# A change to a kernel

A Trainium2 kernel in raw Bass. Each change is traced through the code before it is run; then its result is given, and at the end why.

## The inputs

From the reference program:

~~~python
kernel_name = 'mk_flamingo_gated_d1_seqx_r8_c8f56e'
~~~

The reference program's inputs, by name, type and shape:

~~~text
x: float32 [4, 512, 128]
ctx_1024: float32 [4, 77, 128]
g_xattn: float32 [1]
g_ffn: float32 [1]
L0_xattn_Wq: float32 [128, 128]
L0_xattn_bq: float32 [128]
L0_xattn_Wk: float32 [128, 128]
L0_xattn_bk: float32 [128]
L0_xattn_Wv: float32 [128, 128]
L0_xattn_bv: float32 [128]
L0_xattn_Wo: float32 [128, 128]
L0_xattn_bo: float32 [128]
L0_ffn_Wqkv: float32 [6, 128, 3072]
L0_ffn_q_scale: float32 [6, 64]
L0_ffn_k_scale: float32 [6, 64]
L0_ffn_Wo: float32 [6, 1024, 128]
L0_ffn_ln_g: float32 [6, 128]
L0_ffn_ln_b: float32 [6, 128]
L0_ffn_W1: float32 [6, 128, 682]
L0_ffn_b1: float32 [6, 682]
L0_ffn_W2: float32 [6, 341, 128]
L0_ffn_b2: float32 [6, 128]
~~~

## The kernel

This version passes the check below. Parts that the changes do not touch are left out, as marked.

~~~python
from contextlib import ExitStack
import numpy as np
import concourse.bass as bass
from concourse import mybir
F32 = mybir.dt.float32
BF16 = mybir.dt.bfloat16
ALU = mybir.AluOpType
ACT = mybir.ActivationFunctionType
AX = mybir.AxisListType
P = 128
B, N, C = 4, 512, 128
CTX = 77
DEPTH, HEADS, DH, WIN = 6, 16, 64, 32
INNER = HEADS * DH
DFF = 341
TPG = N // P
GROUPS = DEPTH * B
HALVES = 2
UPG = TPG * HALVES
UNITS = GROUPS * UPG
HU = HEADS // HALVES
HP = HU // 2
UW = HU * DH
NW = P // WIN
BLK = [(0, 128), (128, 128), (256, DFF - 256)]
KO = INNER // P
LN_EPS = 1e-5
NORM_MIN = 1e-12
LN_SHIFT = 2.0 ** 16
SLOTS = UNITS + 22
RINGS = 3
HALF = N // 2
VS = 6
def constants():
    f = np.float32
    half = np.arange(0, DH, 2, dtype=f)
# ... lines 37 to 44 left out
    both = lambda a, b: np.concatenate([a, b], 1)
# ... lines 46 to 54 left out
    first = seen & ((np.arange(P)[:, None] >= WIN) | (j >= WIN))
    mask = np.where(np.stack([first, seen], 1), f(0.0), f(-3.0e38)).astype(f)
    return np.ascontiguousarray(rope), ident, np.ascontiguousarray(mask)
def build(nc, x_in, ctx_in, g_xattn, g_ffn, Wq, bq, Wk, bk, Wv, bv, Wo_x, bo, Wqkv, q_scale, k_scale,
          Wo, ln_g, ln_b, W1, b1, W2, b2, rope_in, mats_in, mask_in, out):
    ctx = ExitStack()
    with ctx:
        def sb(name, shape, dt=F32):
            return ctx.enter_context(nc.sbuf_tensor(name, shape, dt))
        def sem(name):
            return ctx.enter_context(nc.semaphore(name))
        QK = [ctx.enter_context(nc.psum_tensor(f"qk_bank{i}", [P, 2 * UW], F32)) for i in range(2)]
        SC_BANK = ctx.enter_context(nc.psum_tensor("sc_bank", [P, UW], F32))
        RING = [ctx.enter_context(nc.psum_tensor(f"ring_bank{i}", [P, UW], F32)) for i in range(RINGS)]
# ... lines 69 to 96 left out
        seed = sb("seed", [P, 2, 2 * HU])
        step = sb("step", [P, 2 * HU])
        rn = sb("rn", [P, 2, 2 * HU])
        shift_back = sb("shift_back", [P, 1])
        norm_min = sb("norm_min", [P, 2 * HU])
        qT = sb("qT", [P, 2, HP, P])
        kB = sb("kB", [P, HALVES * HP, 2, WIN + N])
        vs = sb("vs", [P, VS, 2, HP, DH])
        vw = sb("vw", [P, 2, NW, 2, HP * DH])
        pr = sb("pr", [P, 2, UW])
        pT = sb("pT", [P, 2, HP, P])
        o = sb("o", [P, 2, UW])
        oT = sb("oT", [P, KO, N])
        mx = sb("mx", [P, 2, HU])
        rs = sb("rs", [P, 2, HU])
        rr = sb("rr", [P, 2, HU])
        free = vw[:, :, :, :, :].rearrange("p k w h n -> p (k w h n)")
        def take(start, groups, width):
            return free[:, start:start + groups * width].rearrange("p (a c) -> p a c", c=width)
        wx_in, wxT = take(0, 4, C), take(512, 4, C)
        ctx_sb, vx = take(1024, B, C)[0:CTX], take(1536, B, C)[0:CTX]
        ctxT, kxT = take(2048, B, CTX), take(2560, B, CTX)
        bcol = sb("bcol", [P, 2])
        gcol = sb("gcol", [P, 2])
        tg = sb("tg", [P, 2])
        quad = lambda ap, n=C: ap.rearrange("p (t c) -> p t c", c=n)
        flat = lambda ap: ap.rearrange("p k q -> p (k q)")
        lane0 = [oT[:, b, :] for b in range(B)]
# ... lines 125 to 151 left out
        vw_dma = [sem(f"vw_dma{i}") for i in range(2)]
        cst_ready = sem("cst_ready")
        zero_ready = sem("zero_ready")
        cols_zero = sem("cols_zero")
        w1_pad = sem("w1_pad")
        vw_zero = sem("vw_zero")
# ... lines 158 to 194 left out
        b_xT = sem("b_xT")
        xT_ready = sem("xT_ready")
        ring_made = [sem(f"ring_made{i}") for i in range(RINGS)]
        ring_read = [sem(f"ring_read{i}") for i in range(RINGS)]
# ... lines 199 to 208 left out
        q_turned = sem("q_turned")
        k_turned = sem("k_turned")
        q_summed = sem("q_summed")
        k_summed = sem("k_summed")
        sc_open = sem("sc_open")
        mask_done = sem("mask_done")
        score_mm = sem("score_mm")
        max_done = sem("max_done")
        sub_done = sem("sub_done")
        exp_done = sem("exp_done")
        sum_done = sem("sum_done")
        rec_done = sem("rec_done")
        dsq_done = sem("dsq_done")
# ... lines 222 to 227 left out
        past = lambda count: max(count, 0)
        def heads(ap, d=DH):
            return ap.rearrange("p (h d) -> p h d", d=d)
        def spread(ap, n):
            return ap.unsqueeze(2).to_broadcast([P, ap.shape[1], n])
        def place(u):
            g, s = u // UPG, u % UPG
            return g, g // B, g % B, s // HALVES, s % HALVES
        def vw_count(u):
            return 16 * sum(2 * NW + (2 if v % UPG >= HALVES else 0) for v in range(u % 2, u + 1, 2))
        turns = {}
        def made(name, i):
            turn = turns[name, i]
            return ring_made[turn % RINGS], turn // RINGS + 1
        def evicted(name, i):
            turn = turns[name, i]
            return ring_read[turn % RINGS], turn // RINGS + 1
        block = ctx.enter_context(nc.Block())
        @block.tensor
        def _(pe):
            def warm(n):
                for _ in range(n):
                    pe.matmul(ps[5][:, 0:P], mean_w[:, :], mean_w[:, :], start=True, stop=True)
# ... lines 251 to 315 left out
            def turn(name, i):
                turns[name, i] = len(turns)
                return turns[name, i]
            def queries_keys(u):
                if not 0 <= u < UNITS:
                    return
                g, layer, b, t, half = place(u)
                if u % UPG == 0 and layer == 0:
                    pe.wait_ge(xT_ready, 2 * (b + 1))
                if u == 1:
                    pe.wait_ge(xT_ready, 4)
                if u % UPG == 0 and layer > 0:
                    pe.wait_ge(*evicted("down", g - B))
                if u % (UPG * B) == 0:
                    pe.wait_ge(w_dma, 16 * 2 * (1 + B * layer))
                pe.wait_ge(qn_done, past(u - 1))
                tok = xT[:, b, t * P:(t + 1) * P]
                for i in range(2):
                    cut = i * INNER + half * UW
                    mm = pe.matmul(QK[u % 2][:, i * UW:(i + 1) * UW], tok, wqkv[:, layer % 2, cut:cut + UW],
                                   start=True, stop=True)
                mm.then_inc(qk_mm, 1)
            def values(u):
                if not 0 <= u < UNITS:
                    return
                g, layer, b, t, half = place(u)
                i = turn("v", u)
                if u == 0:
                    pe.wait_ge(xT_ready, 2 * B)
                cut = 2 * INNER + half * UW
                pe.wait_ge(ring_read[i % RINGS], i // RINGS)
                pe.matmul(RING[i % RINGS][:, :], xT[:, b, t * P:(t + 1) * P], wqkv[:, layer % 2, cut:cut + UW],
                          start=True, stop=True).then_inc(ring_made[i % RINGS], 1)
            def transpose_q(u):
                if not 0 <= u < UNITS:
                    return
                i = turn("q", u)
                pe.wait_ge(ring_read[i % RINGS], i // RINGS)
                pe.wait_ge(q_summed, u + 1)
                for k in range(HP):
                    mm = pe.transpose(RING[i % RINGS][:, k * P:(k + 1) * P], turned[:, u % 2, 0, k * P:(k + 1) * P],
                                      ident[:, :])
                mm.then_inc(ring_made[i % RINGS], 1)
            def transpose_k(u):
                if not 0 <= u < UNITS:
                    return
                i = turn("k", u)
                pe.wait_ge(ring_read[i % RINGS], i // RINGS)
                pe.wait_ge(k_summed, u + 1)
                for k in range(HP):
                    mm = pe.transpose(RING[i % RINGS][:, k * P:(k + 1) * P], turned[:, u % 2, 2, k * P:(k + 1) * P],
                                      ident[:, :])
                mm.then_inc(ring_made[i % RINGS], 1)
            def scores(u):
                if not 0 <= u < UNITS:
                    return
                g, layer, b, t, half = place(u)
                pe.wait_ge(mask_done, u + 1)
                pe.wait_ge(*evicted("q", u))
                for k in range(HP):
                    for w in range(NW):
                        c0 = P * t + WIN * w
                        mm = pe.matmul(heads(SC_BANK[WIN * w:WIN * (w + 1), k * P:(k + 1) * P]),
                                       qT[:, u % 2, k, WIN * w:WIN * (w + 1)],
                                       kB[:, HP * half + k, :, c0:c0 + 2 * WIN], start=False, stop=True,
                                       tile_position=(0, WIN * w), skip_group_check=True)
                mm.then_inc(score_mm, 1)
            def transpose_p(u):
                if not 0 <= u < UNITS:
                    return
                i = turn("p", u)
                pe.wait_ge(ring_read[i % RINGS], i // RINGS)
                pe.wait_ge(exp_done, u + 1)
                for k in range(HP):
                    mm = pe.transpose(RING[i % RINGS][:, k * P:(k + 1) * P], pr[:, u % 2, k * P:(k + 1) * P], ident[:, :])
                mm.then_inc(ring_made[i % RINGS], 1)
            def attend(u):
                if not 0 <= u < UNITS:
                    return
                i = turn("pv", u)
                pe.wait_ge(vw_dma[u % 2], vw_count(u))
                pe.wait_ge(ring_read[i % RINGS], i // RINGS)
                pe.wait_ge(*evicted("p", u))
                for k in range(HP):
                    for w in range(NW):
                        mm = pe.matmul(heads(RING[i % RINGS][WIN * w:WIN * (w + 1), k * P:(k + 1) * P]),
                                       pT[:, u % 2, k, WIN * w:WIN * (w + 1)],
                                       vw[:, u % 2, w, :, k * DH:(k + 1) * DH], start=True, stop=True,
                                       tile_position=(0, WIN * w))
                mm.then_inc(ring_made[i % RINGS], 1)
            def transpose_o(u):
                if not 0 <= u < UNITS:
                    return
                i = turn("o", u)
                pe.wait_ge(ring_read[i % RINGS], i // RINGS)
                pe.wait_ge(*evicted("pv", u))
                for k in range(HP):
                    mm = pe.transpose(RING[i % RINGS][:, k * P:(k + 1) * P], o[:, u % 2, k * P:(k + 1) * P], ident[:, :])
                mm.then_inc(ring_made[i % RINGS], 1)
            def project_out(g, h):
                if not 0 <= g < GROUPS:
                    return
                layer = g // B
                i = turn(f"y{h}", g)
                pe.wait_ge(ring_read[i % RINGS], i // RINGS)
                pe.wait_ge(*evicted("o", UPG * g + UPG // 2 * (h + 1) - 1))
                for k in range(KO):
                    mm = pe.matmul(RING[i % RINGS][:, 0:HALF], wo[:, layer % 2, k, :], oT[:, k, HALF * h:HALF * (h + 1)],
                                   start=(k == 0), stop=(k == KO - 1))
                mm.then_inc(ring_made[i % RINGS], 1)
            def fold_bias(g):
                if not 0 <= g < GROUPS or g % B > 0:
# ... lines 428 to 440 left out
            def mean(g):
                if not 0 <= g < GROUPS:
                    return
                i = turn("mean", g)
                pe.wait_ge(ring_read[i % RINGS], i // RINGS)
                pe.wait_ge(*evicted("y1", g))
                pe.matmul(RING[i % RINGS][:, :], mean_w[:, :], xT[:, g % B, 0:N],
                          start=True, stop=True).then_inc(ring_made[i % RINGS], 1)
            def variance(g):
                if not 0 <= g < GROUPS:
                    return
                i = turn("var", g)
                pe.wait_ge(ring_read[i % RINGS], i // RINGS)
                pe.wait_ge(dsq_done, g + 1)
                pe.matmul(RING[i % RINGS][:, :], mean_w[:, :], dsq[:, :],
                          start=True, stop=True).then_inc(ring_made[i % RINGS], 1)
            def up(name, j, g, k):
                if not 0 <= g < GROUPS:
                    return
                i = turn(f"{name}{k}", g)
                pe.wait_ge(ring_read[i % RINGS], i // RINGS)
                pe.wait_ge(xn_done, g + 1)
                pe.matmul(RING[i % RINGS][:, :], w1[:, DFF * j + k * P:DFF * j + (k + 1) * P], xnT[:, :],
                          start=True, stop=True).then_inc(ring_made[i % RINGS], 1)
            def down(g):
                if not 0 <= g < GROUPS:
                    return
                i = turn("down", g)
                pe.wait_ge(w2_dma, 16 * 2 * (g // B + 1))
                pe.wait_ge(ring_read[i % RINGS], i // RINGS)
                pe.wait_ge(*evicted("a1", g))
                for k, (r, m) in enumerate(BLK):
                    mm = pe.matmul(RING[i % RINGS][:, :], w2[0:m, k, :], uT[0:m, k, :],
                                   start=(k == 0), stop=(k == len(BLK) - 1))
                mm.then_inc(ring_made[i % RINGS], 1)
            def transpose_out(g):
                if not GROUPS - B <= g < GROUPS:
                    return
                i = turn("out", g)
                pe.wait_ge(ring_read[i % RINGS], i // RINGS)
                pe.wait_ge(*evicted("down", g))
                for t in range(TPG):
                    mm = pe.transpose(RING[i % RINGS][:, t * P:(t + 1) * P], xnT[:, t * P:(t + 1) * P], ident[:, :])
                mm.then_inc(ring_made[i % RINGS], 1)
            for n in range(SLOTS):
                g, s = n // UPG, n % UPG
                queries_keys(n)
                attend(n - 5)
                values(n)
                transpose_o(n - 6)
                scores(n - 3)
                transpose_p(n - 4)
                if s == 0:
                    mean(g - 2)
                if s == 2:
                    fold_bias(g - 2)
                if s == 3:
# ... lines 498 to 519 left out
        def _(act):
            act.wait_ge(wxT_mm, 1)
            act.activation(wxT[:, :, :].rearrange("p a c -> p (a c)"), ps[6][:, :], ACT.Copy).then_inc(wxT_ev, 1)
            act.wait_ge(ctxT_mm, 1)
            act.activation(ctxT[:, :, :].rearrange("p b s -> p (b s)"), ps[7][:, 0:B * CTX], ACT.Copy).then_inc(ctxT_ev, 1)
            act.wait_ge(cst_ready, 3)
            act.wait_ge(mats_dma, 16 * 2)
            for b in range(B):
                act.wait_ge(a_xnT, b + 1)
                act.activation(xnT_x[b], first_bank[b][:, :], ACT.Copy).then_inc(a_xnTev, 1)
                if b == 0:
                    act.wait_ge(small_dma, 16 * 6)
# ... lines 532 to 541 left out
            for b in range(B):
                act.wait_ge(a_pT, b + 1)
                act.activation(pT_x[b][0:CTX, :], second_bank[b][0:CTX, :], ACT.Copy).then_inc(a_pTev, 1)
            for b in range(B):
                act.wait_ge(a_rT, b + 1)
                act.activation(rT_x[b], second_bank[b][:, :], ACT.Copy).then_inc(a_rTev, 1)
            for b in range(B):
                act.wait_ge(b_xT, b + 1)
                act.activation(xT[0:64, b, 0:N], second_bank[b][0:64, :], ACT.Copy).then_inc(xT_ready, 1)
                act.activation(xT[64:C, b, 1:N + 1], second_bank[b][64:C, :], ACT.Copy).then_inc(xT_ready, 1)
            act.preload_act_table_set("natural_log_exp_and_others")
            act.wait_ge(zero_ready, 2)
            def squares(u):
                if not 0 <= u < UNITS:
                    return
                act.wait_ge(ss_done, u)
                act.wait_ge(qk_mm, u + 1)
                act.activation(sq[:, :], QK[u % 2][:, :], ACT.Square).then_inc(sq_done, 1)
            def copy_v(u):
                if not 0 <= u < UNITS:
                    return
                i = turns["v", u]
                if u >= VS - 2:
                    act.wait_ge(vw_dma[u % 2], vw_count(u - VS + 2))
                act.wait_ge(ring_made[i % RINGS], i // RINGS + 1)
                act.activation(vs[:, u % VS], RING[i % RINGS][:, :].rearrange("p (k h d) -> p h k d", h=2, d=DH),
                               ACT.Copy).then_inc(ring_read[i % RINGS], 1)
            def norm_seed(u):
                if not 0 <= u < UNITS:
                    return
                act.wait_ge(ssm_done, u + 1)
                act.activation(lnn[:, u % 2, :], ssm[:, u % 2, :], ACT.Ln, scale=LN_SHIFT).then_inc(ln_done, 1)
                act.wait_ge(ln_done, u + 1)
                act.activation(seed[:, u % 2, :], lnn[:, u % 2, :], ACT.Exp, bias=shift_back[:, 0:1],
                               scale=-0.5).then_inc(seed_done, 1)
            def copy_qT(u):
                if not 0 <= u < UNITS:
                    return
                i = turns["q", u]
                act.wait_ge(score_mm, past(u - 1))
                act.wait_ge(ring_made[i % RINGS], i // RINGS + 1)
                act.activation(flat(qT[:, u % 2]), RING[i % RINGS][:, :], ACT.Copy).then_inc(ring_read[i % RINGS], 1)
            def copy_kB(u):
                if not 0 <= u < UNITS:
                    return
                g, layer, b, t, half = place(u)
                i = turns["k", u]
                act.wait_ge(ring_made[i % RINGS], i // RINGS + 1)
                for h in range(2):
                    ev = act.activation(kB[64 * h:64 * h + 64, HP * half:HP * half + HP, h, WIN + P * t:WIN + P * t + P],
                                        RING[i % RINGS][64 * h:64 * h + 64, :].rearrange("p (k q) -> p k q", q=P), ACT.Copy)
                ev.then_inc(ring_read[i % RINGS], 1)
            def fill_mask(u):
                if not 0 <= u < UNITS:
                    return
                if u == 0:
                    act.wait_ge(sc_open, 1)
                act.wait_ge(sub_done, u)
                act.activation(heads(SC_BANK[:, :]), mask_f[:, min(u % UPG // HALVES, 1), :].unsqueeze(1).to_broadcast(
                    [P, HU, 2 * WIN]), ACT.Copy).then_inc(mask_done, 1)
            def exponentials(u):
                if not 0 <= u < UNITS:
                    return
                act.wait_ge(sub_done, u + 1)
                act.activation(pr[:, u % 2, :], pr[:, u % 2, :], ACT.Exp).then_inc(exp_done, 1)
            def copy_pT(u):
                if not 0 <= u < UNITS:
                    return
                i = turns["p", u]
                if u >= 2:
                    act.wait_ge(*made("pv", u - 2))
                act.wait_ge(ring_made[i % RINGS], i // RINGS + 1)
                act.activation(flat(pT[:, u % 2]), RING[i % RINGS][:, :], ACT.Copy).then_inc(ring_read[i % RINGS], 1)
            def copy_oT(u):
                if not 0 <= u < UNITS:
                    return
                g, layer, b, t, half = place(u)
                i = turns["o", u]
                if g > 0:
                    act.wait_ge(*made(f"y{t // 2}", g - 1))
                act.wait_ge(ring_made[i % RINGS], i // RINGS + 1)
                act.activation(oT[:, HP * half:HP * half + HP, t * P:(t + 1) * P],
                               RING[i % RINGS][:, :].rearrange("p (k q) -> p k q", q=P),
                               ACT.Copy).then_inc(ring_read[i % RINGS], 1)
            def square_d(g):
                if not 0 <= g < GROUPS:
                    return
                act.wait_ge(*evicted("mean", g))
                act.activation(dsq[:, :], dT[:, :], ACT.Square).then_inc(dsq_done, 1)
            def rstd_seed(g):
                if not 0 <= g < GROUPS:
                    return
                act.wait_ge(*evicted("var", g))
                act.activation(rstd[:, :], dsq[:, :], ACT.Ln).then_inc(f_ln, 1)
                act.wait_ge(f_ln, g + 1)
                act.activation(rstd[:, :], rstd[:, :], ACT.Exp, scale=-0.5).then_inc(f_seeded, 1)
                act.wait_ge(f_seeded, g + 1)
                act.activation(xnT[:, :], rstd[:, :], ACT.Square, scale=0.5 ** 0.5).then_inc(f_half, 1)
            def gelu_table(g):
                if 0 <= g < GROUPS:
                    act.preload_act_table(ACT.Gelu)
            def exp_table(g):
                if 0 <= g < GROUPS:
                    act.preload_act_table_set("natural_log_exp_and_others")
            def gelu(g, k):
                if not 0 <= g < GROUPS:
                    return
                i, m = turns[f"gate{k}", g], BLK[k][1]
                act.wait_ge(*evicted("fold", g - g % B))
                act.wait_ge(ring_made[i % RINGS], i // RINGS + 1)
                act.activation(uT[0:m, k, :], RING[i % RINGS][0:m, :], ACT.Gelu,
                               bias=b1f[0:m, g // B % 2, 3 + k:4 + k]).then_inc(ring_read[i % RINGS], 1)
            for n in range(SLOTS):
                g, s = n // UPG, n % UPG
# ... lines 656 to 662 left out
                copy_oT(n - 6)
                squares(n)
                copy_pT(n - 4)
                if s == 3:
                    gelu(g - 2, 0)
                    gelu(g - 2, 2)
                copy_kB(n - 2)
                if s == 2:
                    rstd_seed(g - 2)
                if s == 3:
                    gelu(g - 2, 1)
                fill_mask(n - 2)
                if s == 3:
# ... lines 676 to 678 left out
        def _(dve):
            dve.memset(minus_half[:, :], -0.5).then_inc(cst_ready, 1)
            dve.memset(shift_back[:, :], 0.5 * float(np.log(LN_SHIFT))).then_inc(cst_ready, 1)
            dve.memset(norm_min[:, :], NORM_MIN ** 2)
            dve.memset(mean_w[:, :], 1.0 / C).then_inc(cst_ready, 1)
            dve.memset(xT[64:C, :, 0:1], 0.0)
            dve.memset(kB[:, 0:2, :, :], 0.0).then_inc(zero_ready, 1)
            def statistics(b, src, stat):
                for t in range(TPG):
                    dve.bn_stats(stats_x[b][:, t, :], src(b, t)).then_inc(stat, 1)
                dve.wait_ge(stat, 2 * TPG * b + TPG)
                for t in range(TPG):
                    dve.bn_aggr(mv_x[b][:, t, :], stats_x[b][:, t, :]).then_inc(stat, 1)
            def normalise(b, src, dst, stat, rst, done):
                dve.wait_ge(rst, 2 * b + 2)
                dve.wait_ge(stat, 2 * TPG * b + 2 * TPG)
                for t in range(TPG):
                    dve.tensor_scalar(dst[b][:, t, :], src(b, t), mv_x[b][:, t, 0:1], rstd_x[b][:, t:t + 1],
                                      ALU.subtract, ALU.mult).then_inc(done, 1)
# ... lines 698 to 707 left out
            for b in range(B):
# ... lines 709 to 711 left out
                dve.wait_ge(a_mx, b + 1)
                dve.tensor_tensor(pr_x[b], sc, spread(mx_x[b], CTX), ALU.subtract).then_inc(a_sub, 1)
            dve.wait_ge(vx_mm, 1)
            dve.tensor_tensor(vx[:, :, :], heads(ps[7][0:CTX, :], C),
# ... lines 716 to 738 left out
            def sum_squares(u):
                if not 0 <= u < UNITS:
                    return
                dve.wait_ge(sq_done, u + 1)
                dve.tensor_reduce(ss[:, :], heads(sq[:, :]), AX.X, ALU.add).then_inc(ss_done, 1)
            def clamp_squares(u):
                if not 0 <= u < UNITS:
                    return
                dve.wait_ge(ss_done, u + 1)
                dve.tensor_tensor(ssm[:, u % 2, :], ss[:, :], norm_min[:, :], ALU.max).then_inc(ssm_done, 1)
            def newton(u):
                if not 0 <= u < UNITS:
                    return
                sd, r = seed[:, u % 2, :], rn[:, u % 2, :]
                dve.wait_ge(seed_done, u + 1)
                dve.scalar_tensor_tensor(out=step[:, :], in0=sd, scalar=-0.5, in1=sd,
                                         op0=ALU.mult, op1=ALU.mult).then_inc(newton_done, 1)
                dve.wait_ge(newton_done, 2 * u + 1)
                dve.tensor_tensor(step[:, :], step[:, :], ssm[:, u % 2, :], ALU.mult).then_inc(newton_done, 1)
                dve.wait_ge(newton_done, 2 * u + 2)
                dve.scalar_tensor_tensor(out=r, in0=step[:, :], scalar=1.5, in1=sd,
                                         op0=ALU.add, op1=ALU.mult).then_inc(rn_done, 1)
            def scale_k(u):
                if not 0 <= u < UNITS:
                    return
                dve.wait_ge(k_turned, past(2 * (u - 1)))
                dve.wait_ge(rn_done, u + 1)
                dve.tensor_tensor(heads(qkn[:, u % 2, UW:]), heads(QK[u % 2][:, UW:]), spread(rn[:, u % 2, HU:], DH),
                                  ALU.mult).then_inc(kn_done, 1)
            def scale_q(u):
                if not 0 <= u < UNITS:
                    return
                dve.wait_ge(q_turned, past(2 * (u - 1)))
                dve.wait_ge(rn_done, u + 1)
                dve.tensor_tensor(heads(qkn[:, u % 2, 0:UW]), heads(QK[u % 2][:, 0:UW]), spread(rn[:, u % 2, 0:HU], DH),
                                  ALU.mult).then_inc(qn_done, 1)
            def maxima(u):
                if not 0 <= u < UNITS:
                    return
                dve.wait_ge(score_mm, u + 1)
                dve.tensor_reduce(mx[:, u % 2, :], heads(SC_BANK[:, :]), AX.X, ALU.max).then_inc(max_done, 1)
            def less_maxima(u):
                if not 0 <= u < UNITS:
                    return
                if u >= 2:
                    dve.wait_ge(*evicted("p", u - 2))
                dve.wait_ge(max_done, u + 1)
                dve.tensor_tensor(heads(pr[:, u % 2, :]), heads(SC_BANK[:, :]), spread(mx[:, u % 2, :], DH),
                                  ALU.subtract).then_inc(sub_done, 1)
            def sum_p(u):
                if not 0 <= u < UNITS:
                    return
                dve.wait_ge(exp_done, u + 1)
                dve.tensor_reduce(rs[:, u % 2, :], heads(pr[:, u % 2, :]), AX.X, ALU.add).then_inc(sum_done, 1)
            def invert_sum(u):
                if not 0 <= u < UNITS:
                    return
                if u >= 2:
                    dve.wait_ge(*evicted("pv", u - 2))
                dve.wait_ge(sum_done, u + 1)
                dve.reciprocal(rr[:, u % 2, :], rs[:, u % 2, :]).then_inc(rec_done, 1)
            def scale_o(u):
                if not 0 <= u < UNITS:
                    return
                if u >= 2:
                    dve.wait_ge(*evicted("o", u - 2))
                i = turns["pv", u]
                dve.wait_ge(rec_done, u + 1)
                dve.wait_ge(ring_made[i % RINGS], i // RINGS + 1)
                dve.tensor_tensor(heads(o[:, u % 2, :]), heads(RING[i % RINGS][:, :]), spread(rr[:, u % 2, :], DH),
                                  ALU.mult).then_inc(ring_read[i % RINGS], 1)
            def add_attention(g, h):
                if not 0 <= g < GROUPS:
                    return
                i = turns[f"y{h}", g]
                low, high = xT[0:64, g % B, HALF * h:HALF * (h + 1)], xT[64:C, g % B, HALF * h + 1:HALF * (h + 1) + 1]
                dve.wait_ge(ring_made[i % RINGS], i // RINGS + 1)
                dve.tensor_tensor(low, low, RING[i % RINGS][0:64, 0:HALF], ALU.add)
                dve.tensor_tensor(high, high, RING[i % RINGS][64:C, 0:HALF], ALU.add).then_inc(ring_read[i % RINGS], 1)
            def add_bias(g):
                if not 0 <= g < GROUPS or g % B > 0:
                    return
                i, layer = turns["fold", g], g // B
                dve.wait_ge(ring_made[i % RINGS], i // RINGS + 1)
                dve.tensor_tensor(b1f[:, layer % 2, :], RING[i % RINGS][:, 0:6], cols[:, layer, 2:8],
                                  ALU.add).then_inc(ring_read[i % RINGS], 1)
            def centre(g):
                if not 0 <= g < GROUPS:
                    return
                i = turns["mean", g]
                dve.wait_ge(ring_made[i % RINGS], i // RINGS + 1)
                dve.tensor_tensor(dT[:, :], RING[i % RINGS][:, :], xT[:, g % B, 0:N],
                                  ALU.subtract).then_inc(ring_read[i % RINGS], 1)
            def add_eps(g):
                if not 0 <= g < GROUPS:
                    return
                i = turns["var", g]
                dve.wait_ge(ring_made[i % RINGS], i // RINGS + 1)
                dve.tensor_scalar(dsq[:, :], RING[i % RINGS][:, :], LN_EPS, None,
                                  ALU.add).then_inc(ring_read[i % RINGS], 1)
            def rstd_newton(g):
                if not 0 <= g < GROUPS:
                    return
                dve.wait_ge(f_half, g + 1)
                dve.tensor_tensor(dsq[:, :], dsq[:, :], xnT[:, :], ALU.mult).then_inc(f_newton, 1)
                dve.wait_ge(f_newton, g + 1)
                dve.scalar_tensor_tensor(out=rstd[:, :], in0=dsq[:, :], scalar=1.5, in1=rstd[:, :],
                                         op0=ALU.subtract, op1=ALU.mult).then_inc(rstd_done, 1)
            def layer_norm(g):
                if not 0 <= g < GROUPS:
                    return
                dve.wait_ge(rstd_done, g + 1)
                dve.scalar_tensor_tensor(out=xnT[:, :], in0=dT[:, :], scalar=cols[:, g // B, 0:1], in1=rstd[:, :],
                                         op0=ALU.mult, op1=ALU.mult).then_inc(xn_done, 1)
            def gated(g, k):
                if not 0 <= g < GROUPS:
                    return
                i, m = turns[f"a{k}", g], BLK[k][1]
                dve.wait_ge(*evicted(f"gate{k}", g))
                dve.wait_ge(ring_made[i % RINGS], i // RINGS + 1)
                dve.scalar_tensor_tensor(out=uT[0:m, k, :], in0=RING[i % RINGS][0:m, :],
                                         scalar=b1f[0:m, g // B % 2, k:k + 1], in1=uT[0:m, k, :],
                                         op0=ALU.add, op1=ALU.mult).then_inc(ring_read[i % RINGS], 1)
            def add_ffn(g):
                if not 0 <= g < GROUPS:
                    return
                i, layer = turns["down", g], g // B
                low, high = xT[0:64, g % B, 0:N], xT[64:C, g % B, 1:N + 1]
                to = (xnT[0:64, :], xnT[64:C, :]) if layer == DEPTH - 1 else (low, high)
                dve.wait_ge(ring_made[i % RINGS], i // RINGS + 1)
                dve.scalar_tensor_tensor(out=to[0], in0=RING[i % RINGS][0:64, :], scalar=cols[0:64, layer, 8:9], in1=low,
                                         op0=ALU.add, op1=ALU.add)
                dve.scalar_tensor_tensor(out=to[1], in0=RING[i % RINGS][64:C, :], scalar=cols[64:C, layer, 8:9], in1=high,
                                         op0=ALU.add, op1=ALU.add).then_inc(ring_read[i % RINGS], 1)
            def finish(g):
                if not GROUPS - B <= g < GROUPS:
                    return
                i, b = turns["out", g], g % B
                rows = x1[:, TPG * b:TPG * (b + 1), :].rearrange("p t c -> p (t c)")
                dve.wait_ge(ring_made[i % RINGS], i // RINGS + 1)
                dve.scalar_tensor_tensor(out=rows, in0=RING[i % RINGS][:, :], scalar=tg[:, 1:2], in1=rows,
                                         op0=ALU.mult, op1=ALU.add).then_inc(ring_read[i % RINGS], 1)
            for n in range(SLOTS):
                g, s = n // UPG, n % UPG
                sum_p(n - 5)
                newton(n - 2)
                scale_k(n - 2)
                scale_q(n - 2)
                maxima(n - 4)
                invert_sum(n - 5)
                less_maxima(n - 4)
                if s == 1:
                    centre(g - 2)
                if s == 2:
                    add_eps(g - 2)
                if s == 3:
                    add_bias(g - 2)
                if s == 5:
                    gated(g - 2, 2)
# ... lines 898 to 907 left out
                    add_attention(g - 1, 1)
                if s == 4:
                    gated(g - 2, 0)
                scale_o(n - 5)
                if s == 3:
                    layer_norm(g - 2)
                if s == 1:
                    finish(g - 3)
        @block.gpsimd
        def _(pool):
            pool.memset(cols[:, :, :], 0.0).then_inc(cols_zero, 1)
            pool.memset(w1[:, 2 * DFF:], 0.0).then_inc(w1_pad, 1)
            pool.memset(kB[:, 2:, :, :], 0.0).then_inc(zero_ready, 1)
            pool.wait_ge(cst_ready, 1)
            def inverse_roots(stat, rst):
                for b in range(B):
                    pool.wait_ge(stat, 2 * TPG * b + 2 * TPG)
                    pool.tensor_scalar(vare_x[b], mv_x[b][:, :, 1], LN_EPS, None, ALU.add).then_inc(rst, 1)
                    pool.wait_ge(rst, 2 * b + 1)
                    pool.tensor_tensor(rstd_x[b], vare_x[b], minus_half[:, 0:TPG], ALU.pow).then_inc(rst, 1)
            inverse_roots(a_stat, a_rstd)
            pool.wait_ge(cst_dma, 16)
            pool.wait_ge(scale_dma, 16 * 6)
            for t in range(TPG):
                pool.tensor_tensor(tables[:, 0, t, :], rope[:, t, :], scales[:, 0, :], ALU.mult).then_inc(table_ready, 1)
            pool.wait_ge(bo_ready, 1)
            for b in range(B):
                rows = x1[:, TPG * b:TPG * (b + 1), :]
                pool.wait_ge(a_xn, 4 * b + 4)
                pool.tensor_tensor(rows, rows, bo_t.unsqueeze(1).to_broadcast([P, TPG, C]), ALU.add).then_inc(bo_added, 1)
            inverse_roots(b_stat, b_rstd)
            pool.wait_ge(b_xT, B)
            pool.memset(free, 0.0).then_inc(vw_zero, 1)
            halves = lambda ap: ap.rearrange("p (h a d) -> p h a d", a=2, d=DH // 2)
            def turn_by_cos(u, i):
                g, layer, b, t, half = place(u)
                table = tables[:, layer % 2, t, 2 * DH * i:2 * DH * i + DH]
                return pool.tensor_tensor(heads(turned[:, u % 2, 2 * i, :]), heads(qkn[:, u % 2, i * UW:(i + 1) * UW]),
                                          table.unsqueeze(1).to_broadcast([P, HU, DH]), ALU.mult)
            def turn_by_sin(u, i):
                g, layer, b, t, half = place(u)
                table = tables[:, layer % 2, t, 2 * DH * i + DH:2 * DH * (i + 1)]
                return pool.tensor_tensor(
                    halves(turned[:, u % 2, 2 * i + 1, :]), halves(qkn[:, u % 2, i * UW:(i + 1) * UW])[:, :, ::-1, :],
                    table.rearrange("p (a d) -> p a d", a=2).unsqueeze(1).to_broadcast([P, HU, 2, DH // 2]), ALU.mult)
            def turn_q(u):
                if not 0 <= u < UNITS:
                    return
                if u >= 2:
                    pool.wait_ge(*evicted("q", u - 2))
                pool.wait_ge(qn_done, u + 1)
                turn_by_cos(u, 0).then_inc(q_turned, 1)
                turn_by_sin(u, 0).then_inc(q_turned, 1)
            def turn_k(u):
                if not 0 <= u < UNITS:
                    return
                if u >= 2:
                    pool.wait_ge(*evicted("k", u - 2))
                if u % (UPG * B) == 0:
                    pool.wait_ge(table_ready, TPG * (u // (UPG * B) + 1))
                pool.wait_ge(kn_done, u + 1)
                turn_by_cos(u, 1).then_inc(k_turned, 1)
                turn_by_sin(u, 1).then_inc(k_turned, 1)
            def sum_q(u):
                if not 0 <= u < UNITS:
                    return
                pool.wait_ge(q_turned, 2 * u + 2)
                q = turned[:, u % 2, 0, :]
                pool.tensor_tensor(q, q, turned[:, u % 2, 1, :], ALU.add).then_inc(q_summed, 1)
            def sum_k(u):
                if not 0 <= u < UNITS:
                    return
                pool.wait_ge(k_turned, 2 * u + 2)
                k = turned[:, u % 2, 2, :]
                pool.tensor_tensor(k, k, turned[:, u % 2, 3, :], ALU.add).then_inc(k_summed, 1)
            def next_table(g):
                if not 0 <= g < GROUPS - B:
                    return
                layer, part = g // B + 1, g % B
                if part == 0:
                    pool.wait_ge(scale_dma, 16 * 6 * (g // B + 2))
                pool.tensor_tensor(tables[:, (g // B + 1) % 2, part, :], rope[:, part, :], scales[:, layer % 2, :],
                                   ALU.mult).then_inc(table_ready, 1)
# ... lines 991 to 999 left out
        def _(sp):
# ... lines 1001 to 1016 left out
            def layer_scales(layer):
                h = DH // 2
                for i, s in enumerate((q_scale, k_scale)):
                    for dst, src in ((0, 0), (DH, h), (DH + h, 0)):
                        n = DH if dst == 0 else h
                        sp.dma_start(scales[:, layer % 2, 2 * DH * i + dst:2 * DH * i + dst + n],
                                     s[layer:layer + 1, src:src + n].to_broadcast([P, n])).then_inc(scale_dma, 16)
# ... lines 1024 to 1027 left out
            def second_weights(layer):
                sp.dma_start(w2[:, 0:2, :], W2[layer, 0:2 * P, :].rearrange("(i p) n -> p i n", p=P)).then_inc(w2_dma, 16)
                sp.dma_start(w2[0:DFF - 2 * P, 2, :], W2[layer, 2 * P:DFF, :]).then_inc(w2_dma, 16)
# ... lines 1031 to 1041 left out
            def v_copies(u):
# ... lines 1043 to 1047 left out
                if u == 0:
                    sp.wait_ge(vw_zero, 1)
                sp.wait_ge(*evicted("v", u))
                if u >= 2:
                    sp.wait_ge(*made("pv", u - 2))
                for h in range(2):
                    for w in range(NW):
                        if w > 0:
                            sp.dma_start(vw[64 * h:64 * h + 64, k, w, h, :],
                                         rows(src[WIN * (w - 1):WIN * (w + 1), h])).then_inc(vw_dma[k], 16)
                            continue
                        sp.dma_start(vw[64 * h + WIN:64 * h + 64, k, w, h, :],
                                     rows(src[0:WIN, h])).then_inc(vw_dma[k], 16)
                        if s >= HALVES:
                            sp.dma_start(vw[64 * h:64 * h + WIN, k, w, h, :],
                                         rows(vs[P - WIN:P, (u - 2) % VS, h])).then_inc(vw_dma[k], 16)
            def next_projections(g):
                if not 0 <= g < GROUPS - B:
                    return
                q = INNER * 3 // 4
                layer, part = g // B + 1, g % B
                if layer > 1:
                    sp.wait_ge(*evicted("y1", B * (layer - 1) - 1))
                sp.dma_start(wqkv[:, layer % 2, part * q:(part + 1) * q],
                             Wqkv[layer, :, part * q:(part + 1) * q]).then_inc(w_dma, 16)
                sp.dma_start(wo[:, layer % 2, 2 * part:2 * part + 2, :],
                             Wo[layer, 2 * P * part:2 * P * (part + 1), :].rearrange("(k p) n -> p k n", p=P)
                             ).then_inc(w_dma, 16)
            def next_up(g):
                if not 0 <= g < GROUPS - B or g % B != B - 1:
                    return
                sp.wait_ge(*evicted("a1", g))
                sp.dma_start(w1[:, 0:2 * DFF], W1[g // B + 1]).then_inc(w1_dma, 16)
            def next_down(g):
                if not 0 <= g < GROUPS - B or g % B != B - 1:
                    return
                sp.wait_ge(*evicted("down", g))
                second_weights(g // B + 1)
            for n in range(SLOTS):
# ... lines 1087 to 1102 left out
_INS = ["x", "ctx_1024", "g_xattn", "g_ffn", "L0_xattn_Wq", "L0_xattn_bq", "L0_xattn_Wk", "L0_xattn_bk", "L0_xattn_Wv",
        "L0_xattn_bv", "L0_xattn_Wo", "L0_xattn_bo", "L0_ffn_Wqkv", "L0_ffn_q_scale", "L0_ffn_k_scale", "L0_ffn_Wo",
        "L0_ffn_ln_g", "L0_ffn_ln_b", "L0_ffn_W1", "L0_ffn_b1", "L0_ffn_W2", "L0_ffn_b2"]
def kernel(**inputs):
# ... lines 1107 to 1114 left out
    for name, a in given:
        arrays[f"in_{name}_dram"] = a
        args.append(nc.dram_tensor(f"in_{name}_dram", a.shape, _mybir.dt.from_np(a.dtype), kind="ExternalInput").ap())
    out = nc.dram_tensor("out_0_dram", (B, N, C), _mybir.dt.float32, kind="ExternalOutput").ap()
# ... lines 1119 to 1122 left out
~~~

## The check

Each version is built for the chip and then run in the instruction-level simulator with its race detector on. The run must end, and the outputs must be finite and agree with the reference within bounds. A version can fail by a data race, a semaphore race, a deadlock, NaN or inf, wrong values, a read of memory that it has not written, or a refusal by the build. The simulator fills memory that was never written with NaN and refuses most reads of bytes that still belong to an earlier tile.

## Change 1, to the kernel above

~~~diff
--- before.py
+++ after.py
@@ -100,9 +100,9 @@
         shift_back = sb("shift_back", [P, 1])
         norm_min = sb("norm_min", [P, 2 * HU])
         qT = sb("qT", [P, 2, HP, P])
-        kB = sb("kB", [P, HALVES * HP, 2, WIN + N])
+        kT = sb("kT", [P, HALVES * HP, WIN + N])
         vs = sb("vs", [P, VS, 2, HP, DH])
-        vw = sb("vw", [P, 2, NW, 2, HP * DH])
+        vw = sb("vw", [P, 2, NW, HP * DH])
         pr = sb("pr", [P, 2, UW])
         pT = sb("pT", [P, 2, HP, P])
         o = sb("o", [P, 2, UW])
@@ -110,12 +110,10 @@
         mx = sb("mx", [P, 2, HU])
         rs = sb("rs", [P, 2, HU])
         rr = sb("rr", [P, 2, HU])
-        free = vw[:, :, :, :, :].rearrange("p k w h n -> p (k w h n)")
-        def take(start, groups, width):
-            return free[:, start:start + groups * width].rearrange("p (a c) -> p a c", c=width)
-        wx_in, wxT = take(0, 4, C), take(512, 4, C)
-        ctx_sb, vx = take(1024, B, C)[0:CTX], take(1536, B, C)[0:CTX]
-        ctxT, kxT = take(2048, B, CTX), take(2560, B, CTX)
+        chunk = lambda c, groups, width: kT[:, c, WIN:WIN + groups * width].rearrange("p (a c) -> p a c", c=width)
+        wx_in, wxT = chunk(0, 4, C), chunk(1, 4, C)
+        ctx_sb, vx = chunk(2, B, C)[0:CTX], chunk(3, B, C)[0:CTX]
+        ctxT, kxT = chunk(4, B, CTX), chunk(5, B, CTX)
         bcol = sb("bcol", [P, 2])
         gcol = sb("gcol", [P, 2])
         tg = sb("tg", [P, 2])
@@ -212,6 +210,7 @@
         k_summed = sem("k_summed")
         sc_open = sem("sc_open")
         mask_done = sem("mask_done")
+        first_half = sem("first_half")
         score_mm = sem("score_mm")
         max_done = sem("max_done")
         sub_done = sem("sub_done")
@@ -366,20 +365,50 @@
                     mm = pe.transpose(RING[i % RINGS][:, k * P:(k + 1) * P], turned[:, u % 2, 2, k * P:(k + 1) * P],
                                       ident[:, :])
                 mm.then_inc(ring_made[i % RINGS], 1)
-            def scores(u):
-                if not 0 <= u < UNITS:
-                    return
+            def score(u, k, w, h):
                 g, layer, b, t, half = place(u)
-                pe.wait_ge(mask_done, u + 1)
-                pe.wait_ge(*evicted("q", u))
+                rows, c0 = slice(DH * h, DH * (h + 1)), P * t + WIN * w
+                return pe.matmul(SC_BANK[WIN * w:WIN * (w + 1), (2 * k + h) * DH:(2 * k + h + 1) * DH],
+                                 qT[rows, u % 2, k, WIN * w:WIN * (w + 1)], kT[rows, HP * half + k, c0:c0 + 2 * WIN],
+                                 start=False, stop=True, tile_position=(DH * h, WIN * w), skip_group_check=True)
+            def value(u, k, w, h):
+                rows, bank = slice(DH * h, DH * (h + 1)), RING[turns["pv", u] % RINGS]
+                return pe.matmul(bank[WIN * w:WIN * (w + 1), (2 * k + h) * DH:(2 * k + h + 1) * DH],
+                                 pT[rows, u % 2, k, WIN * w:WIN * (w + 1)], vw[rows, u % 2, w, k * DH:(k + 1) * DH],
+                                 start=True, stop=True, tile_position=(DH * h, WIN * w), skip_group_check=True)
+            def scores_values(us, uv):
+                s_on, v_on = 0 <= us < UNITS, 0 <= uv < UNITS
+                if s_on:
+                    pe.wait_ge(mask_done, us + 1)
+                    pe.wait_ge(*evicted("q", us))
+                if v_on:
+                    i = turn("pv", uv)
+                    pe.wait_ge(vw_dma[uv % 2], vw_count(uv))
+                    pe.wait_ge(ring_read[i % RINGS], i // RINGS)
+                    pe.wait_ge(*evicted("p", uv))
                 for k in range(HP):
                     for w in range(NW):
-                        c0 = P * t + WIN * w
-                        mm = pe.matmul(heads(SC_BANK[WIN * w:WIN * (w + 1), k * P:(k + 1) * P]),
-                                       qT[:, u % 2, k, WIN * w:WIN * (w + 1)],
-                                       kB[:, HP * half + k, :, c0:c0 + 2 * WIN], start=False, stop=True,
-                                       tile_position=(0, WIN * w), skip_group_check=True)
-                mm.then_inc(score_mm, 1)
+                        if s_on:
+                            last_score = score(us, k, w, 0)
+                        if v_on:
+                            last_value = value(uv, k, w, 1)
+                if s_on:
+                    last_score.then_inc(first_half, 1)
+                if v_on:
+                    last_value.then_inc(first_half, 1)
+            def scores_values_rest(us, uv):
+                s_on, v_on = 0 <= us < UNITS, 0 <= uv < UNITS
+                pe.wait_ge(first_half, past(min(us + 1, UNITS)) + past(min(uv + 1, UNITS)))
+                for k in range(HP):
+                    for w in range(NW):
+                        if s_on:
+                            last_score = score(us, k, w, 1)
+                        if v_on:
+                            last_value = value(uv, k, w, 0)
+                if s_on:
+                    last_score.then_inc(score_mm, 1)
+                if v_on:
+                    last_value.then_inc(ring_made[turns["pv", uv] % RINGS], 1)
             def transpose_p(u):
                 if not 0 <= u < UNITS:
                     return
@@ -388,20 +417,6 @@
                 pe.wait_ge(exp_done, u + 1)
                 for k in range(HP):
                     mm = pe.transpose(RING[i % RINGS][:, k * P:(k + 1) * P], pr[:, u % 2, k * P:(k + 1) * P], ident[:, :])
-                mm.then_inc(ring_made[i % RINGS], 1)
-            def attend(u):
-                if not 0 <= u < UNITS:
-                    return
-                i = turn("pv", u)
-                pe.wait_ge(vw_dma[u % 2], vw_count(u))
-                pe.wait_ge(ring_read[i % RINGS], i // RINGS)
-                pe.wait_ge(*evicted("p", u))
-                for k in range(HP):
-                    for w in range(NW):
-                        mm = pe.matmul(heads(RING[i % RINGS][WIN * w:WIN * (w + 1), k * P:(k + 1) * P]),
-                                       pT[:, u % 2, k, WIN * w:WIN * (w + 1)],
-                                       vw[:, u % 2, w, :, k * DH:(k + 1) * DH], start=True, stop=True,
-                                       tile_position=(0, WIN * w))
                 mm.then_inc(ring_made[i % RINGS], 1)
             def transpose_o(u):
                 if not 0 <= u < UNITS:
@@ -485,10 +500,10 @@
             for n in range(SLOTS):
                 g, s = n // UPG, n % UPG
                 queries_keys(n)
-                attend(n - 5)
+                scores_values(n - 3, n - 5)
                 values(n)
+                scores_values_rest(n - 3, n - 5)
                 transpose_o(n - 6)
-                scores(n - 3)
                 transpose_p(n - 4)
                 if s == 0:
                     mean(g - 2)
@@ -550,7 +565,7 @@
                 act.activation(xT[0:64, b, 0:N], second_bank[b][0:64, :], ACT.Copy).then_inc(xT_ready, 1)
                 act.activation(xT[64:C, b, 1:N + 1], second_bank[b][64:C, :], ACT.Copy).then_inc(xT_ready, 1)
             act.preload_act_table_set("natural_log_exp_and_others")
-            act.wait_ge(zero_ready, 2)
+            act.wait_ge(zero_ready, 1)
             def squares(u):
                 if not 0 <= u < UNITS:
                     return
@@ -581,16 +596,15 @@
                 act.wait_ge(score_mm, past(u - 1))
                 act.wait_ge(ring_made[i % RINGS], i // RINGS + 1)
                 act.activation(flat(qT[:, u % 2]), RING[i % RINGS][:, :], ACT.Copy).then_inc(ring_read[i % RINGS], 1)
-            def copy_kB(u):
+            def copy_kT(u):
                 if not 0 <= u < UNITS:
                     return
                 g, layer, b, t, half = place(u)
                 i = turns["k", u]
                 act.wait_ge(ring_made[i % RINGS], i // RINGS + 1)
-                for h in range(2):
-                    ev = act.activation(kB[64 * h:64 * h + 64, HP * half:HP * half + HP, h, WIN + P * t:WIN + P * t + P],
-                                        RING[i % RINGS][64 * h:64 * h + 64, :].rearrange("p (k q) -> p k q", q=P), ACT.Copy)
-                ev.then_inc(ring_read[i % RINGS], 1)
+                act.activation(kT[:, HP * half:HP * half + HP, WIN + P * t:WIN + P * t + P],
+                               RING[i % RINGS][:, :].rearrange("p (k q) -> p k q", q=P),
+                               ACT.Copy).then_inc(ring_read[i % RINGS], 1)
             def fill_mask(u):
                 if not 0 <= u < UNITS:
                     return
@@ -666,7 +680,7 @@
                 if s == 3:
                     gelu(g - 2, 0)
                     gelu(g - 2, 2)
-                copy_kB(n - 2)
+                copy_kT(n - 2)
                 if s == 2:
                     rstd_seed(g - 2)
                 if s == 3:
@@ -682,7 +696,7 @@
             dve.memset(norm_min[:, :], NORM_MIN ** 2)
             dve.memset(mean_w[:, :], 1.0 / C).then_inc(cst_ready, 1)
             dve.memset(xT[64:C, :, 0:1], 0.0)
-            dve.memset(kB[:, 0:2, :, :], 0.0).then_inc(zero_ready, 1)
+            dve.memset(kT[:, :, 0:WIN], 0.0).then_inc(zero_ready, 1)
             def statistics(b, src, stat):
                 for t in range(TPG):
                     dve.bn_stats(stats_x[b][:, t, :], src(b, t)).then_inc(stat, 1)
@@ -888,6 +902,7 @@
                 invert_sum(n - 5)
                 less_maxima(n - 4)
                 if s == 1:
+                    finish(g - 3)
                     centre(g - 2)
                 if s == 2:
                     add_eps(g - 2)
@@ -911,13 +926,11 @@
                 scale_o(n - 5)
                 if s == 3:
                     layer_norm(g - 2)
-                if s == 1:
-                    finish(g - 3)
         @block.gpsimd
         def _(pool):
             pool.memset(cols[:, :, :], 0.0).then_inc(cols_zero, 1)
             pool.memset(w1[:, 2 * DFF:], 0.0).then_inc(w1_pad, 1)
-            pool.memset(kB[:, 2:, :, :], 0.0).then_inc(zero_ready, 1)
+            pool.memset(vw[:, :, :, :], 0.0).then_inc(vw_zero, 1)
             pool.wait_ge(cst_ready, 1)
             def inverse_roots(stat, rst):
                 for b in range(B):
@@ -936,8 +949,6 @@
                 pool.wait_ge(a_xn, 4 * b + 4)
                 pool.tensor_tensor(rows, rows, bo_t.unsqueeze(1).to_broadcast([P, TPG, C]), ALU.add).then_inc(bo_added, 1)
             inverse_roots(b_stat, b_rstd)
-            pool.wait_ge(b_xT, B)
-            pool.memset(free, 0.0).then_inc(vw_zero, 1)
             halves = lambda ap: ap.rearrange("p (h a d) -> p h a d", a=2, d=DH // 2)
             def turn_by_cos(u, i):
                 g, layer, b, t, half = place(u)
@@ -1053,13 +1064,13 @@
                 for h in range(2):
                     for w in range(NW):
                         if w > 0:
-                            sp.dma_start(vw[64 * h:64 * h + 64, k, w, h, :],
+                            sp.dma_start(vw[64 * h:64 * h + 64, k, w, :],
                                          rows(src[WIN * (w - 1):WIN * (w + 1), h])).then_inc(vw_dma[k], 16)
                             continue
-                        sp.dma_start(vw[64 * h + WIN:64 * h + 64, k, w, h, :],
+                        sp.dma_start(vw[64 * h + WIN:64 * h + 64, k, w, :],
                                      rows(src[0:WIN, h])).then_inc(vw_dma[k], 16)
                         if s >= HALVES:
-                            sp.dma_start(vw[64 * h:64 * h + WIN, k, w, h, :],
+                            sp.dma_start(vw[64 * h:64 * h + WIN, k, w, :],
                                          rows(vs[P - WIN:P, (u - 2) % VS, h])).then_inc(vw_dma[k], 16)
             def next_projections(g):
                 if not 0 <= g < GROUPS - B:
~~~

### Trace

**1. Hunks, in order.**
- `kB` [P,8,2,544] becomes `kT` [P,8,544], and `vw` loses its `h` axis.
- Prologue scratch (`wx_in`, `wxT`, `ctx_sb`, `vx`, `ctxT`, `kxT`) moves from `vw` to `kT` columns WIN onward.
- New semaphore `first_half`.
- `scores` and `attend` become `scores_values` and `scores_values_rest`, with 64-row PE tiles. `attend` is removed, and the loop calls are reordered around `values(n)`.
- ACT waits `zero_ready` 1 instead of 2. `copy_kB` becomes `copy_kT`.
- DVE zeroes only `kT[:, :, 0:WIN]`. `finish(g - 3)` moves to before `centre(g - 2)`.
- Pool zeroes `vw` at the start, and its later `b_xT` wait and `free` memset go.
- `v_copies` destinations lose `h`.

**2. Shapes and space.** HU = 8, HP = 4. Chunks 0 to 5 lie inside 8. The widest is 4·128 = 512, so columns 32 to 544 exactly. Both buffers shrink, so no space sum is needed.

**3. Who writes `kT` before a score reads it?** For u = 0 (t = 0, half 0), w = 0 reads columns 0:64 and w = 3 reads 96:160. Columns 0:32 come from the DVE memset; 32:160 come from `copy_kT(0)`. For u = 2 (t = 1), w = 0 reads 128:192, where 128:160 is from u = 0 and 160:288 from u = 2. At t = 3, w = 3 ends at 384 + 96 + 64 = 544. Nothing unwritten or left from scratch is read. The zeros reach PE through `act.wait_ge(zero_ready, 1)`, ACT's later copies and `evicted("q", us)`. The DVE memset is now the only increment printed, so threshold 1 is reachable.

**4. Can `copy_kT(0)` overwrite scratch still in use?** It writes chunks 0 to 3 after `ring_made` for `k(0)`, a PE transpose issued after the prologue. The Trainium skill's TensorE page says matmuls start and complete in program order, so earlier PE reads of `wx_in`, `wxT`, `ctx_sb` and `vx` are finished. `copy_kT(1)` covers chunks 4 and 5 the same way. The DVE zeroing touches columns 0:32 only, disjoint from every chunk. Scratch is safe.

**5. Arithmetic of the split.** The old operand multiplied all 128 rows of `qT` by a block-diagonal pair. The new score uses rows 64h:64h+64 of both operands and writes columns (2k+h)·64, the old position k·128 + h·64. `pT` row h·64+j is key j of head h, since `pr` columns within a pair run (h, key). `vw` rows 64h:64h+64 receive exactly that head's window. The value columns also match.

**6. PSUM bits.** Scores keep `start=False` onto the mask from ACT. Each column gets one matmul, and no matmul with `start=True` targets SC_BANK in the loop. Values use `start=True` on disjoint columns that never accumulate. The Trainium skill's PSUM page says such a start clears bits and not data, so the second half leaves the first half's results alone.

**7. Do two row tiles meet in one bank?** The PSUM page warns that different row tiles may not write one bank at once. First half: score h=0 is row tile 0 on SC_BANK, value h=1 is row tile 64 on the `pv` ring bank. Second half swaps them. Between stands `pe.wait_ge(first_half, ...)`:
- n = 3: us = 0, uv = -2, wait 1 + 0; one increment made.
- n = 5: us = 2, uv = 0, wait 3 + 1 = 4; increments 1, 1, 2 make 4.
- n = 100: us = 97, uv = 95, wait 98 + 96 = 194.
- n = 213: wait 192 + 192 = 384, all made.

The threshold is always the whole total issued so far, so no subset of increments can meet it. `values(n)` in between takes the next turn, hence another ring bank. Row start 64 with 64 rows and column starts 0, 32, 64, 96 are aligned tile positions.

**8. Completion signals.** `score_mm` and the `pv` `ring_made` come from the second half's last matmuls, after the first half was waited for. So `copy_qT`, `copy_pT`, `v_copies` and `scale_o` still see both halves complete. `turns["pv", uv]` is set in `scores_values` before `value` uses it.

**9. Does scoring earlier make a cycle?** At PE slot n, `scores_values` needs `mask_done` n-2, given by `fill_mask(n-3)` in ACT slot n-1. That needs `sub_done` n-3, given by `less_maxima(n-4)` in DVE slot n, before `scale_o(n-5)`. `maxima(n-4)` needs scores from PE slot n-1. None of these printed links needs this slot's `values(n)` or `transpose_o(n-6)`. `evicted("q", n-3)` has its turn from an earlier PE slot. The exact ACT position of `copy_qT` lies in lines 656 to 662, left out, so a cycle through `copy_v(n)` is not shown. Ring turn order stays pv, v, o, p.

**10. `vw` and its zeroing.** Pool's early memset is no longer shared with scratch. `sp.wait_ge(vw_zero, 1)` precedes the first copies. For t = 0, w = 0, rows 64h:64h+32 hold zeros or finite older values, multiplied by masked probabilities of 0. The DMA count per unit is 8, or 10 when s ≥ 2, as `vw_count` says.

**11. Was the removed `pool.wait_ge(b_xT, B)` protecting later Pool work?** The next printed Pool writes are to `turned`, behind `kn_done` and `qn_done`, themselves behind `qk_mm` from PE after its prologue. In-order PE completion covers PE's earlier reads.

**12. Does moving `finish` close a cycle?** It now waits for the `out` bank before `centre(g-2)` and `scale_o(n-5)` in DVE slot s = 1. If `transpose_out` ran in PE slot s = 1 after `transpose_p`, it would stand behind `p`, whose ring slot is the one `pv(n-5)` used and only `scale_o(n-5)` frees; that would hang. If it ran in slot s = 0 within two turns of `mean`, it would need neither `centre` nor `scale_o` of the next slot. Its call is in lines 498 to 519, left out. The printed pairs `mean` at s = 0 with `centre` at s = 1, and `fold_bias` at s = 2 with `add_bias` at s = 3, show DVE consuming one slot later, which fits s = 0. No printed line closes the cycle, so it remains a possibility.

**13. `finish` data.** It reads `out`'s bank and `x1`. `centre` writes `dT` and reads `xT`. No operand is shared, so only timing is at stake.

**14. Weighing.** The riskiest new access is two row tiles writing SC_BANK and the `pv` bank; the `first_half` wait with the full running total closes it. Data, scratch lifetime and completion signals hold. The residual risk is a hang from the earlier `finish`, dependent on an unprinted call. The forecast is a pass, with deadlock as the main alternative.

Verdict before the run: it passes the check (chance of passing: 73 in 100).

### Result

The version passed the check. It also gave the right result on a Trainium2 chip.

## Why change 1 passed

A near version failed with a data race:

~~~text
PsumBankConflict: PSUM bank conflict (core 0): PE WRITE(sc_bank) and the earlier PE WRITE(sc_bank) both use PSUM bank 4, partitions 0-31, and nothing orders them: the earlier instruction is PE instruction #182 and engine PE is only synchronized with PE instructions through #166. PSUM collision: two Tensor Engine matmuls from different row tiles (stationary operands at SBUF partitions 0 and 64, tiling mode 64x32) write the same PSUM bank quadrant (partitions 0-31 and 0-31) without ordering. The PE array runs different row tiles of one tiling mode concurrently; on trn2 this is NRT error 1004 (PSUM_COLLISION) at 4 or more fp32 columns per matmul and silently wrong sums at 1-2 columns.
[cut]
~~~

From that version to this one (the hunks that bear on the fault; 2 others are left out):

~~~diff
--- before.py
+++ after.py
@@ -211,4 +211,5 @@
         sc_open = sem("sc_open")
         mask_done = sem("mask_done")
+        first_half = sem("first_half")
         score_mm = sem("score_mm")
         max_done = sem("max_done")
@@ -386,15 +387,27 @@
                     pe.wait_ge(ring_read[i % RINGS], i // RINGS)
                     pe.wait_ge(*evicted("p", uv))
-                for first in range(2):
-                    for k in range(HP):
-                        for w in range(NW):
-                            if s_on:
-                                last_score = score(us, k, w, first)
-                            if v_on:
-                                last_value = value(uv, k, w, 1 - first)
+                for k in range(HP):
+                    for w in range(NW):
+                        if s_on:
+                            last_score = score(us, k, w, 0)
+                        if v_on:
+                            last_value = value(uv, k, w, 1)
+                if s_on:
+                    last_score.then_inc(first_half, 1)
+                if v_on:
+                    last_value.then_inc(first_half, 1)
+            def scores_values_rest(us, uv):
+                s_on, v_on = 0 <= us < UNITS, 0 <= uv < UNITS
+                pe.wait_ge(first_half, past(min(us + 1, UNITS)) + past(min(uv + 1, UNITS)))
+                for k in range(HP):
+                    for w in range(NW):
+                        if s_on:
+                            last_score = score(us, k, w, 1)
+                        if v_on:
+                            last_value = value(uv, k, w, 0)
                 if s_on:
                     last_score.then_inc(score_mm, 1)
                 if v_on:
-                    last_value.then_inc(ring_made[i % RINGS], 1)
+                    last_value.then_inc(ring_made[turns["pv", uv] % RINGS], 1)
             def transpose_p(u):
                 if not 0 <= u < UNITS:
@@ -488,7 +501,8 @@
                 g, s = n // UPG, n % UPG
                 queries_keys(n)
+                scores_values(n - 3, n - 5)
                 values(n)
+                scores_values_rest(n - 3, n - 5)
                 transpose_o(n - 6)
-                scores_values(n - 3, n - 5)
                 transpose_p(n - 4)
                 if s == 0:
~~~

The weak place is the 64-row split. `score` now uses `tile_position=(DH * h, WIN * w)`, so row tiles 0 and 64 both write each quadrant of `SC_BANK`. `value` does the same on its ring bank. The Trainium skill's PSUM page says different row tiles may not access one bank at the same time and that software must order them. In-order start and completion alone does not provide that.

Here h=0 scores and h=1 values come first. `pe.wait_ge(first_half, past(min(us + 1, UNITS)) + past(min(uv + 1, UNITS)))` then holds PE until both last matmuls of that half have completed. The threshold is every increment issued so far: 1 at n=3, 4 at n=5, 384 at the end. During either half the two row tiles address different banks, and `values(n)` has a further ring bank.

From one unit to the next, `mask_done` covers `SC_BANK` and the `ring_read` wait covers the ring bank.

The near version ran both passes as `for first in range(2)` with no wait between them. Its message names two PE writes of `sc_bank`, row tiles 0 and 64, mode 64x32, partitions 0-31, unordered. The differing lines `last_score.then_inc(first_half, 1)`, `last_value.then_inc(first_half, 1)` and the wait remove exactly that.

The trace in hindsight. Step 7 decided it: it named the row-tile rule, the alternation of banks and the `first_half` wait, and its sums 1, 4, 194 and 384 recount correctly. Step 7 left out the boundary between one unit's second half and the next unit's first half on the same bank; step 9's chain through `mask_done` happens to cover `SC_BANK`. Step 12 placed `transpose_out` by analogy, since its call is left out, and step 9 left the position of `copy_qT` open; the pass settles that neither hangs. Step 4 also relied on a partly unprinted prologue, and step 6 on unprinted setup of the written bits. The near version's diff does not show why `finish` was moved.

To carry over. When a PE matmul is split into row tiles, check that writes from different row tiles of one tiling mode to the same PSUM bank quadrant are separated by a wait on completion or an explicit drain, within a unit and between units, even though all of them sit on the PE queue.
